# A change to a kernel

A Trainium2 kernel in raw Bass for eight cores. Each change is traced through the code before it is run; then its result is given, and at the end why.

## The inputs

The reference program's inputs, by name, type and shape, before any split over the cores:

~~~text
L0_attn_x: float32 [2, 1024, 128]
L0_attn_Wq: float32 [128, 128]
L0_attn_Wk: float32 [128, 128]
L0_attn_Wv: float32 [128, 128]
L0_attn_Wo: float32 [128, 128]
L0_attn_b_o: float32 [128]
L0_attn_rel_k_emb: float32 [65, 8]
L0_attn_rel_v_emb: float32 [65, 8]
L0_ffn_ln1_g: float32 [128]
L0_ffn_ln1_b: float32 [128]
L0_ffn_ln2_g: float32 [128]
L0_ffn_ln2_b: float32 [128]
L0_ffn_Wq: float32 [128, 128]
L0_ffn_bq: float32 [128]
L0_ffn_Wk: float32 [128, 128]
L0_ffn_bk: float32 [128]
L0_ffn_Wv: float32 [128, 128]
L0_ffn_bv: float32 [128]
L0_ffn_Wp: float32 [128, 128]
L0_ffn_bp: float32 [128]
L0_ffn_gate_W: float32 [128, 8]
L0_ffn_gate_b: float32 [8]
L0_ffn_exp_W1: float32 [8, 128, 512]
L0_ffn_exp_b1: float32 [8, 512]
L0_ffn_exp_W2: float32 [8, 512, 128]
L0_ffn_exp_b2: float32 [8, 128]
L1_attn_ln1_g: float32 [128]
L1_attn_ln1_b: float32 [128]
L1_attn_Wq: float32 [128, 1024]
L1_attn_Wk: float32 [128, 1024]
L1_attn_Wv: float32 [128, 1024]
L1_attn_Wo: float32 [1024, 128]
L1_attn_ln2_g: float32 [128]
L1_attn_ln2_b: float32 [128]
L1_attn_Wf1: float32 [128, 512]
L1_attn_Wf2: float32 [512, 128]
L1_ffn_W: float32 [128, 128]
L1_ffn_Wp: float32 [32, 128]
L1_ffn_bp: float32 [32]
L1_ffn_sim: float32 [32, 4]
L1_ffn_temp: float32 [1]
L1_ffn_Wd0: float32 [1, 128]
L1_ffn_Wu0: float32 [128, 1]
L1_ffn_Wd1: float32 [2, 128]
L1_ffn_Wu1: float32 [128, 2]
L1_ffn_Wd2: float32 [4, 128]
L1_ffn_Wu2: float32 [128, 4]
L1_ffn_Wd3: float32 [8, 128]
L1_ffn_Wu3: float32 [128, 8]
~~~

## The kernel

This version passes the check below. Parts that the changes do not touch are left out, as marked.

~~~python
from contextlib import ExitStack
import numpy as np
import concourse.bass as bass
import concourse.mybir as mybir
F32 = mybir.dt.float32
F32R = mybir.dt.float32r
BF16 = mybir.dt.bfloat16
U32 = mybir.dt.uint32
ALU = mybir.AluOpType
ACT = mybir.ActivationFunctionType
AX = mybir.AxisListType
P = 128
CORES = 8
BATCH, S, D = 2, 1024, 128
PER_BATCH = CORES // BATCH
T = S
NT = T // P
NS = S // P
H, DK = 16, 8
HEADS = 2 * H
FIRST_R = 12
REL = 32
NREL = 2 * REL + 1
WIN = P + 2 * REL
E, HID = 8, 512
LH, LD = 16, 64
# ... lines 27 to 31 left out
BANK = 512
QUAD = BANK // P
NCH = T // BANK
OWN = S // PER_BATCH // P
PRIOR = NS - OWN
RING = 4
EPS = 1e-5
MASKED = -1e38
LEAST = -3e38
# ... lines 41 to 54 stand in the diff
                  ("router_b", PROJ), ("temp", 1), ("slots", E), ("place", PER_BATCH + PRIOR)]:
    ROWS[_name] = (_at, _n)
# ... lines 57 to 67 left out
for _name, _n in [("l_q", LH * LD), ("l_k", LH * LD), ("l_v", LH * LD), ("l_o", LH * LD), ("f1", DF),
                  ("f2", DF), ("base", D), ("router", PROJ), ("down", RSUM)]:
    MATS1[_name] = (_at, _n)
# ... lines 71 to 77 stand in the diff
PAIR_TERMS = ((0, 0), (1, 0), (0, 1))
RGROUPS = [(0, 6), (6, 11), (11, 16)]
def chained(eng, sem, start=0):
    done = [0]
    def link(ins):
        done[0] += 1
        ins.then_inc(sem, 1)
        eng.wait_ge(sem, start + done[0])
    link.done = done
# ... lines 87 to 91 left out
def is_relative(n):
    return FIRST_R <= n < FIRST_R + H
def head_of(n):
    return n - FIRST_R if is_relative(n) else n if n < FIRST_R else n - H
# ... lines 96 to 101 left out
def norm_stats_tensors(sb, tag, tiles=NT):
# ... lines 103 to 106 left out
def layer_norm(nc, dve, link, N, src, dst, var_ready, std_ready, turn, ready, tiles=NT):
# ... lines 108 to 134 left out
def norm_variances(nc, link, N, src, var_ready):
    tiles = N.shift.shape[1]
# ... lines 137 to 161 left out
def stage_normalize(nc, G, M):
    with ExitStack() as ctx:
        def sb(name, shape, dt=F32):
            return ctx.enter_context(nc.sbuf_tensor(name, shape, dt))
        def sem(name):
            return ctx.enter_context(nc.semaphore(f"n0_{name}"))
        N = twice_normed_tensors(sb, "n0", NT)
# ... lines 169 to 179 left out
        made = sem("made")
        shaped = sem("shaped")
# ... lines 182 to 187 left out
        def _(sp):
            sp.dma_start(G.xt[:, :, :], M.x.rearrange("(t p) d -> p t d", p=P)).then_inc(x_in, 16)
            sp.dma_start(G.cols[:, :], M.cols).then_inc(par_in, 16)
            sp.dma_start(G.rows[:, :], M.rows.partition_broadcast(P)).then_inc(par_in, 16)
# ... lines 192 to 194 left out
        def _(pool):
            nc.gpsimd.memset(G.zeros[:, :], 0.0).then_inc(made, 1)
            nc.gpsimd.memset(G.ident[:, :], 0.0).then_inc(made, 1)
# ... lines 198 to 207 stand in the diff
            nc.gpsimd.affine_select(out=G.mask_ij[:, :], in_=G.mask_ij[:, :], compare_op=ALU.is_ge, fill=MASKED,
                                    base=0, pattern=[[-1, P]], channel_multiplier=1).then_inc(shaped, 1)
            nc.gpsimd.affine_select(out=G.mask_ji[:, :], in_=G.mask_ji[:, :], compare_op=ALU.is_ge, fill=MASKED,
# ... lines 211 to 220 stand in the diff
            nc.gpsimd.affine_select(out=G.after_first[:, :], in_=G.after_first[:, :], compare_op=ALU.is_gt,
                                    fill=0.0, base=0, pattern=[[1, P]],
                                    channel_multiplier=-1).then_inc(shaped, 1)
        @block.vector
        def _(dve):
# ... lines 226 to 232 left out
            for c in range(NCH):
                dve.wait_ge(h1_turned, c + 1)
                nc.vector.tensor_scalar(G.h1T[:, c * BANK:(c + 1) * BANK], h1_ps[c][:, :], G.col("ln1_g"),
                                        G.col("ln1_b"), ALU.mult, ALU.add).then_inc(h1_kept, 1)
# ... lines 237 to 262 left out
def load_head(sp, G, M, n, parts=range(PIECES)):
    u, relative = n % RING, is_relative(n)
    q_array, k_arrays = (0, (1, 2)) if relative else (3, (4,))
    piece_size = P * S
    def rows(array, piece, step, count):
# ... lines 268 to 299 left out
def stage_project(nc, G, M):
    inv = 1.0 / float(np.sqrt(DK))
    with ExitStack() as ctx:
        def sb(name, shape, dt=F32):
            return ctx.enter_context(nc.sbuf_tensor(f"p_{name}", shape, dt))
        def sem(name):
            return ctx.enter_context(nc.semaphore(f"p_{name}"))
# ... lines 307 to 312 left out
        rel_sb = G.rel_sb
# ... lines 314 to 339 left out
        def _(sp):
# ... lines 341 to 350 left out
            sp.wait_ge(slot_ready, 4 + RING)
# ... lines 352 to 354 left out
        def _(pool):
            pool.wait_ge(rel_w_in, 32)
            nc.gpsimd.tensor_tensor(rel_w[:, :], rel_w[:, :], rel_w_first[:, :],
                                    ALU.subtract).then_inc(rel_w_ready, 1)
            nc.gpsimd.memset(G.q[:, :, :], 0.0).then_inc(slot_ready, 1)
            nc.gpsimd.memset(G.ks[:, :, :, :], 1.0).then_inc(slot_ready, 1)
            nc.gpsimd.memset(G.vs[:, :, :, :], 0.0).then_inc(slot_ready, 1)
            pool.wait_ge(slot_ready, 3)
# ... lines 363 to 370 stand in the diff
                nc.gpsimd.tensor_copy(G.rel_last[:, :, t], rel_sb[:, t, :, NREL - 1])
        @block.scalar
        def _(act):
            nc.scalar.mul(bq_scaled[:, :], G.col("bq"), inv).then_inc(bias_ready, 1)
            act.wait_ge(bias_ready, 1)
            for n, (kind, a, c) in enumerate(jobs):
                act.wait_ge(projected, n + 1)
                if kind == "proj":
                    cols = slice(c * BANK, (c + 1) * BANK)
# ... lines 380 to 382 left out
                else:
                    h0, h1 = RGROUPS[c]
                    nc.scalar.copy(rel_sb[:, a, h0:h1, :], proj_ps[n % RINGS][:, 0:(h1 - h0) * NREL].rearrange(
                        "p (h r) -> p h r", r=NREL)).then_inc(proj_kept, 1)
# ... lines 387 to 403 left out
        def _(pe):
            def job(n):
# ... lines 406 to 413 left out
                else:
# ... lines 415 to 417 left out
                    nc.tensor.matmul(ps[:, 0:(h1 - h0) * NREL], G.proj_r[:, 0, a * P:(a + 1) * P],
                                     rel_w[:, h0 * NREL:h1 * NREL], start=True, stop=True).then_inc(projected, 1)
# ... lines 420 to 432 left out
            for t in range(NT):
                project_values(t)
# ... lines 435 to 443 stand in the diff
    MAX_1_AT = 4
    SUMS_AT = 2
    NEAR_RING = 3
# ... lines 447 to 459 left out
    for n in range(HEADS):
        done = 0
        for j in range(NS):
            row = []
# ... lines 464 to 479 left out
    turn_of = {item: i for i, item in enumerate(a_order)}
# ... lines 481 to 484 left out
    with ExitStack() as ctx:
        def sb(name, shape, dt=F32):
            return ctx.enter_context(nc.sbuf_tensor(f"h_{name}", shape, dt))
        def sem(name):
            return ctx.enter_context(nc.semaphore(f"h_{name}"))
        q, ks, vs, rel = G.q, G.ks, G.vs, G.rel
        probs = sb("probs", [P, NS, S])
# ... lines 492 to 496 left out
        near = sb("near", [P, NEAR_RING, NS, WIN])
        win_sb = [sb(f"win{i}", [P, NS, WIN]) for i in range(2)]
# ... lines 499 to 505 stand in the diff
        b_ps = [ctx.enter_context(nc.psum_tensor(f"h_b_ps{i}", [P, S], F32)) for i in range(2)]
        o_ps = ctx.enter_context(nc.psum_tensor("h_o_ps", [P, 2, P], F32))
        max_in = [sem(f"max_in{i}") for i in range(RING)]
        values_ready = sem("values_ready")
# ... lines 510 to 513 left out
        a_used = sem("a_used")
        b_scored = sem("b_scored")
        exp_done = sem("exp_done")
        pv_done = sem("pv_done")
        sum_kept = sem("sum_kept")
        floor_ready = sem("floor_ready")
# ... lines 520 to 527 stand in the diff
        block = ctx.enter_context(nc.Block())
        @block.sync
        def _(sp):
            def maxima(n):
                sp.wait_ge(a_used, turn_of["max", n, 0] + 1)
                sp.dma_start(q[AROWS:SROWS, n % RING, :], neg_maxT[:, n % 2, :]).then_inc(max_in[n % RING], 16)
            def store_window(i):
                sp.wait_ge(win_kept, i * NS + NS)
                sp.dma_start(bass.AP(M.window.tensor, i * (S * WIN), [[WIN, P], [P * WIN, NS], [1, WIN]]),
                             win_sb[i % 2][:, :, :]).then_inc(win_stored[i % 2], 16)
# ... lines 538 to 543 left out
            for n in range(HEADS):
# ... lines 545 to 559 left out
                if n < NT:
                    sp.dma_start(bass.AP(M.rel.tensor, n * P * RROW + RPAD, [[RROW, P], [1, H * NREL]]),
                                 G.rel_sb[:, n, :, :].rearrange("p h r -> p (h r)")).then_inc(G.rel_stored, 16)
                if n == FIRST_R + H + 1:
                    for i in range(2):
                        sp.wait_ge(win_stored[i], 16 * (H // 2))
# ... lines 566 to 571 left out
        def _(pool):
            cut_link = chained(pool, cut_chain)
            def prepare(n):
# ... lines 575 to 581 stand in the diff
            def cut_array(a):
                if a:
                    pool.wait_ge(pieces_stored, 16 * a)
                cut_in_pieces(nc.gpsimd, cut_link, pieces, rest, G.proj_r[:, a, :]).then_inc(cut, 1)
            def zero_edges():
                pool.wait_ge(cut, 3)
                pool.wait_ge(pieces_stored, 16 * 3)
                for i in range(2):
# ... lines 590 to 607 stand in the diff
                    prepare(n + 3)
                if n in (0, 2, 4):
                    cut_array(n // 2)
# ... lines 611 to 616 stand in the diff
                head = head_of(n)
                if i == 0:
                    act.wait_ge(chain, n * 5 + 1)
                    if head == 0:
# ... lines 621 to 633 stand in the diff
                    act.wait_ge(b_scored, n * NS + j + 1)
                    if n >= 1:
                        act.wait_ge(pv_done, (n - 1) * NS + j + 1)
                    lo = 0 if is_relative(n) else j * P
                    nc.scalar.activation(probs[:, j, lo:S], b_ps[j % 2][:, lo:S], ACT.Exp).then_inc(exp_done, 1)
                    if is_relative(n):
# ... lines 640 to 645 stand in the diff
            def near_and_rest(i, lo, hi):
                first, end = max(lo, i * P - REL), min(hi, i * P + P + REL)
# ... lines 648 to 652 left out
            def max_piece(n, x):
# ... lines 654 to 659 left out
                else:
                    head = head_of(n)
# ... lines 662 to 678 left out
            def negate_max(n, step):
                row = neg_row[:, n % NEAR_RING, :]
# ... lines 681 to 698 left out
            def keep_turned(n):
                turn = turn_of["max", n, 0]
                dve.wait_ge(a_scored, turn + 1)
                if n >= 2:
                    dve.wait_ge(max_in[(n - 2) % RING], 16 * ((n - 2) // RING + 1))
                nc.vector.tensor_copy(neg_maxT[:, n % 2, :], a_ps[turn % A_BANKS][0:PIECES * NS, 0:P // 2].bitcast(
                    BF16)).then_inc(a_used, 1)
            def keep_out(n):
                turn = turn_of["sums", n, 0]
                dve.wait_ge(a_scored, turn + 1)
                att, w = (G.att, VCOLS) if is_relative(n) else (G.catt, DK + 1)
# ... lines 710 to 718 stand in the diff
                max_piece(n, x)
                if x < len(STEPS_AFTER) and n >= 2:
# ... lines 721 to 730 left out
            for n in range(HEADS):
                for j in range(NS):
                    for kind, m, x in beside[n, j]:
                        if kind == "piece":
                            find_max(m, x)
                        elif kind == "sums":
# ... lines 737 to 744 stand in the diff
            def free_bank(turn):
                if turn >= A_BANKS:
                    pe.wait_ge(a_used, turn - A_BANKS + 1)
                return a_ps[turn % A_BANKS]
            def score_piece(n, x):
                turn = turn_of["piece", n, x]
                i, hf, lo, hi = halves(n)[x]
                u, relative = n % RING, is_relative(n)
# ... lines 753 to 800 left out
                last.then_inc(b_scored, 1)
            def weigh_values(n, j):
# ... lines 803 to 815 stand in the diff
                turn = turn_of["sums", n, 0]
                pe.wait_ge(sum_kept, n + 1)
# ... lines 818 to 828 left out
            for n in range(HEADS):
                pe.wait_ge(max_in[n % RING], 16 * (n // RING + 1))
                for j in range(NS):
                    score_keys(n, j)
                    row, due = beside[n, j], range(weighed, weighed_after(n, j))
# ... lines 834 to 851 left out
def stage_combine_and_experts(nc, G, M):
    GROUPS = NT // QUAD
    CHUNKS = STRIPS * RCH
# ... lines 855 to 858 left out
    HC = HID // P
    work = [(e, c) for e in range(E - 2) for c in range(NCH)] + [(e, c) for c in range(NCH) for e in (E - 2, E - 1)]
    with ExitStack() as ctx:
        def sb(name, shape, dt=F32):
# ... lines 863 to 873 stand in the diff
        yr = G.v_rel[:, :, :, :].rearrange("p h t d -> p (h t d)").rearrange("p (t d) -> p t d", t=NT)
        yc = G.v_causal[:, :, :, :].rearrange("p h t d -> p (h t d)").rearrange("p (t d) -> p t d", t=NT)
        yT = sb("yT", [P, GROUPS, BANK])
        N = norm_stats_tensors(sb, "n")
# ... lines 878 to 903 left out
        norm_ps = [bank[3], bank[4]]
        logit_ps = bank[4]
# ... lines 906 to 911 stand in the diff
        mixed = sem("mixed")
        mixT_kept = sem("mixT_kept")
        mix_turned = sem("mix_turned")
        base_ready = sem("base_ready")
# ... lines 916 to 962 left out
        def finish(ops, link, c):
            tiles = slice(c * QUAD, (c + 1) * QUAD)
# ... lines 965 to 967 left out
        def _(sp):
# ... lines 969 to 989 left out
            for e in range(2, E):
                if e + 1 < E:
                    load_weights(e + 1)
                load_gate(e)
            sp.wait_ge(layer1_in, 16)
# ... lines 995 to 1006 stand in the diff
            for e in range(E):
                pool.wait_ge(weights_in[e % 2], 32 * (e // 2 + 1))
                if e >= 2:
                    pool.wait_ge(hidden, (e - 1) * NCH * HC)
# ... lines 1011 to 1014 left out
                for part in CUTS_AFTER.get(e, ()):
                    pool.wait_ge(layer1_in, 16)
                    size = 3 * LH * LD // CUTS
                    cols = slice(part * size, (part + 1) * size)
# ... lines 1019 to 1022 left out
        def _(act):
            def keep_turned(t):
                g, k = divmod(t, QUAD)
                for b in range(TURNS):
                    act.wait_ge(turned, t * TURNS + b + 1)
                    nc.scalar.copy(by_relT[0:CROWS, g, b * QUAD:(b + 1) * QUAD, k * P:(k + 1) * P],
                                   turn_ps[b][0:CROWS, :, :]).then_inc(turn_kept, 1)
# ... lines 1030 to 1037 left out
            def keep_r(g):
                act.wait_ge(r_turned, g + 1)
                act.wait_ge(c_done, GROUPS)
                nc.scalar.copy(yT[:, g, :], bank[7][:, :]).then_inc(rT_kept, 1)
            def b1(e, k):
                at = EXP_B1 + e * HC + k
                return G.cols[:, at:at + 1]
            def gelu(unit):
# ... lines 1046 to 1048 left out
                for k in range(HC):
                    act.wait_ge(hidden, unit * HC + k + 1)
                    if unit >= 1:
                        act.wait_ge(mid_cut, (unit - 1) * HC + k + 1)
# ... lines 1053 to 1063 stand in the diff
            keep_mix(0)
            keep_turned(QUAD + 1)
            keep_turned(QUAD + 2)
# ... lines 1067 to 1074 left out
            for c in range(NCH):
                act.wait_ge(gates_turned, c + 1)
                nc.scalar.copy(gatesT[:, c * BANK:(c + 1) * BANK], bank[6 + c % 2][0:E, :]).then_inc(gatesT_kept, 1)
            for unit in range(2, UNITS):
                gelu(unit)
            def silu(c):
                tiles = slice(c * QUAD, (c + 1) * QUAD)
# ... lines 1082 to 1091 left out
            nc.scalar.copy(G.h1T_pair[:, 0, 0:BANK], h1T[:, :]).then_inc(h1T_rounded, 1)
# ... lines 1093 to 1095 left out
        def _(dve):
            link = chained(dve, chain)
            def mixed_values(g):
                tiles = slice(g * QUAD, (g + 1) * QUAD)
                y = yr[:, tiles, :].rearrange("p t (h d) -> p h t d", d=DK)
                dve.wait_ge(mix_turned, g + 1)
                link(nc.vector.tensor_tensor(y, mix_ps.rearrange("p t (h d) -> p h t d", d=DK),
                                             G.att[:, :, tiles, 0:DK], ALU.add))
                nc.vector.tensor_tensor(y, y, inv_r[:, :, tiles].unsqueeze(3).to_broadcast([P, H, QUAD, DK]),
                                        ALU.mult).then_inc(yr_ready, 1)
            def keep_mixer(g):
# ... lines 1107 to 1116 stand in the diff
                tiles = slice(g * QUAD, (g + 1) * QUAD)
# ... lines 1118 to 1123 stand in the diff
                nc.vector.tensor_scalar(h2T[:, c * BANK:(c + 1) * BANK], norm_ps[c][:, :], G.col("ln2_g"),
                                        G.col("ln2_b"), ALU.mult, ALU.add).then_inc(h2T_kept, 1)
            mixed_values(0)
            for c in range(NCH):
                cols = slice(c * BANK, (c + 1) * BANK)
                dve.wait_ge(h2T_kept, c + 1)
                link(nc.vector.tensor_copy(h2T_pair[:, 0, cols], h2T[:, cols]))
                nc.vector.tensor_tensor(h2T_pair[:, 1, cols], h2T[:, cols], h2T_pair[:, 0, cols].bitcast(F32),
                                        ALU.subtract).then_inc(h2T_cut, 1)
# ... lines 1133 to 1158 left out
            slots = G.row("slots").unsqueeze(1).to_broadcast([P, NT, E])
# ... lines 1160 to 1172 left out
            def add_back(c):
                dve.wait_ge(turned_back, c + 1)
                tiles = G.x2[:, c * QUAD:(c + 1) * QUAD, :]
                nc.vector.tensor_tensor(tiles, tiles, quad[4 + c], ALU.add
                                        ).then_inc(added, 1)
            for unit in range(UNITS):
# ... lines 1179 to 1188 left out
                cols = slice(c * BANK, (c + 1) * BANK)
# ... lines 1190 to 1207 left out
            nc.vector.tensor_tensor(G.h1T_pair[:, 1, 0:BANK], h1T[:, :], G.h1T_pair[:, 0, 0:BANK].bitcast(F32),
                                    ALU.subtract)
            norm_variances(nc, link, G.N2, G.xt[:, QUAD:NT, :], var_ready)
        @block.tensor
# ... lines 1212 to 1218 stand in the diff
                    if t and k == 0:
                        pe.wait_ge(turn_kept, (t - 1) * TURNS + b + 1)
                    at = m // RCH * SROW + CHUNK_AT[m % RCH]
                    last = nc.tensor.transpose(turn_ps[b][0:CROWS, k, :], flat[:, at:at + CROWS], G.ident[:, :])
# ... lines 1223 to 1244 left out
            def turn_c(g):
                pe.wait_ge(yc_ready, 1)
                for k in range(QUAD):
                    last = nc.tensor.transpose(c_ps[g][:, k, :], yc[:, g * QUAD + k, :], G.ident[:, :])
                last.then_inc(c_turned, 1)
# ... lines 1250 to 1314 left out
                last.then_inc(turned_back, 1)
# ... lines 1316 to 1325 stand in the diff
            turn(3)
            mix(0)
# ... lines 1328 to 1373 left out
def stage_linear_attention(nc, G, M):
# ... lines 1375 to 1378 left out
    PAIRS = LH // 2
    VA = LD + 1
    HP = PAIRS // 2
# ... lines 1382 to 1424 left out
        before = [j for j in order[:order.index(job)] if j[0] != "st" and bank_of(j) == bank_of(job)]
# ... lines 1426 to 1428 left out
    with ExitStack() as ctx:
        def sb(name, shape, dt=F32):
            return ctx.enter_context(nc.sbuf_tensor(f"l_{name}", shape, dt))
        def sem(name):
            return ctx.enter_context(nc.semaphore(f"l_{name}"))
        N = G.N2
# ... lines 1435 to 1444 left out
        att = sb("att", [P, OWN, PAIRS, 2, LD])
# ... lines 1446 to 1498 left out
        def _(act):
            for job in order:
# ... lines 1501 to 1507 left out
                elif kind == "h1":
                    act.wait_ge(shift_ready, 1)
                    for t in range(PRIOR, NS):
                        at = t - QUAD
# ... lines 1512 to 1516 left out
                elif kind == "v":
# ... lines 1518 to 1521 left out
                    if t < PRIOR:
                        at = PER_BATCH + t
# ... lines 1524 to 1557 left out
        def _(dve):
# ... lines 1559 to 1562 left out
            for job in order:
# ... lines 1564 to 1608 left out
                elif kind == "logit":
# ... lines 1610 to 1622 left out
                    link(nc.vector.tensor_tensor(pick[:, :, :], G.row("slots")[:, 0:NE1].unsqueeze(1).to_broadcast(
                        [P, OWN, NE1]), top_slot[:, :].unsqueeze(2).to_broadcast([P, OWN, NE1]), ALU.is_equal))
# ... lines 1625 to 1629 left out
                    at = 0
# ... lines 1631 to 1640 left out
                elif kind == "num":
# ... lines 1642 to 1654 left out
                    sums = src[:, 0:HP * VA].rearrange("p (h d) -> p h d", d=VA)
# ... lines 1656 to 1666 left out
        def _(pe):
# ... lines 1668 to 1673 left out
            for job in order:
# ... lines 1675 to 1686 left out
                elif kind in ("k", "v"):
# ... lines 1688 to 1690 left out
                    at = MATS1[f"l_{kind}"][0] + g * BANK
# ... lines 1692 to 1704 left out
                elif kind == "s":
                    a, g, i = job[1] // 4, job[1] // 2 % 2, job[1] % 2
                    pe.wait_ge(dve_kept, count(dve_jobs, ("qk", 4 + 2 * g + 1)))
                    rows, cols = slice(i * LD, (i + 1) * LD), slice(a * P, (a + 1) * P)
# ... lines 1709 to 1728 left out
                elif kind == "num":
# ... lines 1730 to 1734 left out
                    rows, cols = slice(i * LD, (i + 1) * LD), slice(a * P, (a + 1) * P)
# ... lines 1736 to 1787 left out
def stage_adapters(nc, G, M):
# ... lines 1789 to 1791 left out
    with ExitStack() as ctx:
        def sb(name, shape, dt=F32):
            return ctx.enter_context(nc.sbuf_tensor(f"a_{name}", shape, dt))
        def sem(name):
            return ctx.enter_context(nc.semaphore(f"a_{name}"))
        N = norm_stats_tensors(sb, "n", OWN)
# ... lines 1798 to 1800 left out
        mixer = sb("mixer", [P, OWN, D])
# ... lines 1802 to 1858 left out
def recurrent_block_kernel(nc, out, **ins):
    def scratch(name, shape, dt=F32):
        return nc.dram_tensor(name, shape, dt).ap()
    M = Named(**ins)
    M.out = out
    M.split = scratch("split", [5, PIECES, P, S], BF16)
    M.rel = scratch("rel", [S, RROW])
    M.gates = scratch("gates", [E, T])
    M.window = scratch("window", [H, S, WIN])
    with ExitStack() as ctx:
        def sb(name, shape, dt=F32):
            return ctx.enter_context(nc.sbuf_tensor(name, shape, dt))
        G = Named()
        G.stored = ctx.enter_context(nc.semaphore("out_stored"))
        G.xt = sb("xt", [P, NT, D])
        G.xn = sb("xn", [P, NT, D])
        G.mixer = sb("mixer", [P, NT, D])
        G.x2 = sb("x2", [P, NT, D])
# ... lines 1877 to 1888 stand in the diff
        G.col = lambda name: G.cols[:, COL[name]:COL[name] + 1]
        G.row = lambda name: G.rows[:, ROWS[name][0]:ROWS[name][0] + ROWS[name][1]]
        G.mat = lambda name: G.mats[:, MATS[name][0]:MATS[name][0] + MATS[name][1]]
        spare = over_next(nc, "results", [P, 2 * 3 * LH * LD], F32)
        G.qkv_pair = sb("qkv_pair", [P, 2, 3 * LH * LD], F32R)
        views, at = {}, 0
        for name, width in (("att", VCOLS), ("catt", DK + 1), ("v_rel", DK), ("v_causal", DK)):
            views[name] = spare[:, at:at + H * NS * width].rearrange("p (h t d) -> p h t d", h=H, t=NS)
            at += H * NS * width
        G.att, G.catt, G.v_rel, G.v_causal = (views[name] for name in ("att", "catt", "v_rel", "v_causal"))
# ... lines 1899 to 1904 stand in the diff
        G.h1T_pair = sb("h1T_pair", [P, 2, T], F32R)
        G.far = spare[:, 0:H * NS].rearrange("p (h t) -> p h t", h=H)
        G.rel_last = spare[:, H * NS:2 * H * NS].rearrange("p (h t) -> p h t", h=H)
        at = 2 * H * NS
        G.rv_w = spare[:, at:at + 2 * STRIPS * RCH * 32].rearrange("p (i m w) -> p i m w", i=2, w=32)
        G.N2 = twice_normed_tensors(sb, "n2", NT - QUAD)
        with ExitStack() as layer0:
            def sb0(name, shape, dt=F32):
                return layer0.enter_context(nc.sbuf_tensor(name, shape, dt))
            G.loaded = [layer0.enter_context(nc.semaphore(f"loaded{i}")) for i in range(RING)]
            G.rel_stored = layer0.enter_context(nc.semaphore("rel_stored"))
            G.rel_loaded = [layer0.enter_context(nc.semaphore(f"rel_loaded{i}")) for i in range(RING)]
            G.rv_in = layer0.enter_context(nc.semaphore("rv_in"))
            G.rv_ready = layer0.enter_context(nc.semaphore("rv_ready"))
            G.by_rel_in = [layer0.enter_context(nc.semaphore(f"by_rel_in{i}")) for i in range(NT // 2)]
            with ExitStack() as heads:
                def sbh(name, shape, dt=F32):
                    return heads.enter_context(nc.sbuf_tensor(name, shape, dt))
# ... lines 1923 to 1941 left out
def layout(inputs, core):
    batch, part = divmod(core, PER_BATCH)
    f = lambda name: np.asarray(inputs[name])
    chunks = lambda w: w.reshape(-1, P, w.shape[-1]).transpose(1, 0, 2).reshape(P, -1)
# ... lines 1946 to 1952 stand in the diff
    mats = [f("L0_attn_Wq").T, f("L0_attn_Wk").T, f("L0_attn_Wv").T, f("L0_attn_Wo").T, f("L0_ffn_Wq"),
            f("L0_ffn_Wk"), f("L0_ffn_Wv"), f("L0_ffn_Wp"), f("L0_ffn_gate_W")]
    mats1 = [f("L1_attn_Wq"), f("L1_attn_Wk"), f("L1_attn_Wv"), chunks(f("L1_attn_Wo")), f("L1_attn_Wf1"),
             chunks(f("L1_attn_Wf2")), f("L1_ffn_W").T, f("L1_ffn_Wp").T,
             np.concatenate([f(f"L1_ffn_Wd{i}") for i in range(NE1)], 0).T]
    rk_block = np.zeros((H, DK, H, NREL), np.float32)
    rk_block_first = np.zeros((H, DK, H, NREL), np.float32)
    rv_strips = np.zeros((P, STRIPS, RCH, H // STRIPS, DK), np.float32)
# ... lines 1961 to 1968 stand in the diff
        rk_block_first[h, :, h, :] = np.broadcast_to(rk[0][:, None], (DK, NREL))
    return {
        "x": f("L0_attn_x")[batch],
        "cols": np.stack(cols, 1), "rows": np.concatenate(rows), "mats": np.concatenate(mats, 1),
# ... lines 1973 to 1991 left out
~~~

## The check

Each version is built for the chip and then run in the instruction-level simulator with its race detector on. The run must end, and the outputs must be finite and agree with the reference within bounds. A version can fail by a data race, a semaphore race, a deadlock, NaN or inf, wrong values, a read of memory that it has not written, or a refusal by the build. The simulator fills memory that was never written with NaN and refuses most reads of bytes that still belong to an earlier tile.

## Change 1, to the kernel above

~~~diff
--- before.py
+++ after.py
@@ -41,14 +41,18 @@
 PIECES = 3
 AROWS = 96
 SROWS = AROWS + PIECES
-VCOLS = DK + 1 + NS
+BLOCK = 32
+CUMULATED = 2 * P // BLOCK
+VCOLS = DK + 1 + CUMULATED
 RPAD = P
 RROW = RPAD + H * NREL
 COLS = ["ln1_g", "ln1_b", "ln2_g", "ln2_b", "bq", "bk", "rk_first", "rk_last",
         "l1_ln1_g", "l1_ln1_b", "l1_ln2_g", "l1_ln2_b"]
 COL = {name: n for n, name in enumerate(COLS)}
 EXP_B1 = len(COLS)
-NCOLS = EXP_B1 + E * HID // P
+TAIL_COL = EXP_B1 + E * HID // P
+TAIL = REL - 1
+NCOLS = TAIL_COL + TAIL
 ROWS = {}
 _at = 0
 for _name, _n in [("b_o", D), ("bv", D), ("bp", D), ("gate_b", E), ("rv_first", D),
@@ -71,7 +75,8 @@
     _at += _n
 NMATS1 = _at
 STRIPS = 4
-SROW = H // STRIPS * NREL
+KEPT = 2 * REL
+SROW = H // STRIPS * KEPT
 RCH = (SROW + P - 1) // P
 CROWS = (SROW + RCH - 1) // RCH
 CHUNK_AT = [min(c * CROWS, SROW - CROWS) for c in range(RCH)]
@@ -198,10 +203,9 @@
             nc.gpsimd.memset(G.identb[:, :], 0.0).then_inc(made, 1)
             nc.gpsimd.memset(G.mask_ij[:, :], 0.0).then_inc(made, 1)
             nc.gpsimd.memset(G.mask_ji[:, :], 0.0).then_inc(made, 1)
-            for m in (G.causal01[:, :], G.far_sign[:, 0:P - REL], G.before_last[:, :], G.after_first[:, :]):
+            for m in (G.causal01[:, :], G.before_last[:, :], G.after_first[:, :]):
                 nc.gpsimd.memset(m, 1.0).then_inc(made, 1)
-            nc.gpsimd.memset(G.far_sign[:, P - REL:P], 0.0).then_inc(made, 1)
-            pool.wait_ge(made, 10)
+            pool.wait_ge(made, 8)
             for m in (G.ident, G.identb):
                 nc.gpsimd.affine_select(out=m[:, :], in_=m[:, :], compare_op=ALU.not_equal, fill=1.0, base=0,
                                         pattern=[[-1, P]], channel_multiplier=1).then_inc(shaped, 1)
@@ -211,10 +215,6 @@
                                     base=0, pattern=[[1, P]], channel_multiplier=-1).then_inc(shaped, 1)
             nc.gpsimd.affine_select(out=G.causal01[:, :], in_=G.causal01[:, :], compare_op=ALU.is_ge, fill=0.0,
                                     base=0, pattern=[[1, P]], channel_multiplier=-1).then_inc(shaped, 1)
-            for cols, fill in ((slice(0, P - REL), 0.0), (slice(P - REL, P), -1.0)):
-                nc.gpsimd.affine_select(out=G.far_sign[:, cols], in_=G.far_sign[:, cols], compare_op=ALU.is_ge,
-                                        fill=fill, base=cols.start, pattern=[[1, cols.stop - cols.start]],
-                                        channel_multiplier=-1).then_inc(shaped, 1)
             nc.gpsimd.affine_select(out=G.before_last[:, :], in_=G.before_last[:, :], compare_op=ALU.is_gt,
                                     fill=0.0, base=0, pattern=[[-1, P]],
                                     channel_multiplier=1).then_inc(shaped, 1)
@@ -363,8 +363,9 @@
             nc.gpsimd.memset(G.vs[:, :, :, DK:VCOLS], 1.0).then_inc(slot_ready, 1)
             pool.wait_ge(slot_ready, 4)
             for u in range(RING):
-                nc.gpsimd.affine_select(out=G.vs[:, u, :, DK + 1:VCOLS], in_=G.vs[:, u, :, DK + 1:VCOLS],
-                                        compare_op=ALU.is_ge, fill=0.0, base=-P, pattern=[[P, NS], [-P, NS]],
+                marks = G.vs[:, u, :, DK + 1:VCOLS].rearrange("p (c i) k -> p c i k", i=2)
+                nc.gpsimd.affine_select(out=marks, in_=marks, compare_op=ALU.is_ge, fill=0.0, base=-BLOCK,
+                                        pattern=[[0, NS // 2], [P, 2], [-BLOCK, CUMULATED]],
                                         channel_multiplier=1).then_inc(slot_ready, 1)
             for t in range(NT):
                 pool.wait_ge(proj_kept, kept_after[len(jobs) - (NT - t - 1) * len(RGROUPS) - 1])
@@ -435,9 +436,16 @@
                 for n in rest[t * len(rest) // NT:(t + 1) * len(rest) // NT]:
                     job(n)
 def load_by_rel(sp, G, M, t):
-    sp.dma_start(G.rel_sb[:, t, :, 0:NREL - 1],
-                 bass.AP(M.window.tensor, t * P * WIN, [[WIN + 1, P], [S * WIN, H], [1, NREL - 1]])
+    sp.dma_start(G.by_rel[:, t, :, 1:KEPT],
+                 bass.AP(M.window.tensor, t * P * WIN + 1, [[WIN + 1, P], [S * WIN, H], [1, KEPT - 1]])
                  ).then_inc(G.by_rel_in[t // 2], 16)
+def mask_tail(pool, nc, G, k, tail):
+    tiles = slice(2 * k, 2 * k + 2)
+    pool.wait_ge(G.by_rel_in[k], 32)
+    return nc.gpsimd.tensor_tensor(
+        tail.rearrange("p (h r) -> p h r", r=TAIL),
+        G.by_rel[:, tiles, :, KEPT - TAIL:KEPT].rearrange("p t h r -> p (t h) r"),
+        G.cols[:, TAIL_COL:TAIL_COL + TAIL].unsqueeze(1).to_broadcast([P, 2 * H, TAIL]), ALU.mult)
 def stage_attention(nc, G, M):
     A_BANKS = 3
     MAX_AT = 1
@@ -499,7 +507,8 @@
         pieces = win_sb[0][:, :, :].rearrange("p j w -> p (j w)").bitcast(BF16).rearrange(
             "p (c s) -> p c s", c=PIECES)
         rest = win_sb[1][:, :, :].rearrange("p j w -> p (j w)")[:, 0:S]
-        far_sb = G.mixer
+        vs_before = G.mixer[:, :, :].rearrange("p t d -> p (t d)").rearrange("p (u j w) -> p u j w", u=RING, j=NS)
+        vs_beyond = G.x2[:, :, :].rearrange("p t d -> p (t d)").rearrange("p (u j w) -> p u j w", u=RING, j=NS)
         exp_of_0 = sb("exp_of_0", [P, 1])
         sumT = sb("sumT", [P, 2, P])
         a_ps = [ctx.enter_context(nc.psum_tensor(f"h_a_ps{i}", [P, BANK], F32)) for i in range(A_BANKS)]
@@ -520,8 +529,8 @@
         win_kept = sem("win_kept")
         edges_zero = sem("edges_zero")
         win_stored = [sem(f"win_stored{i}") for i in range(2)]
-        far_masked = sem("far_masked")
-        far_summed = sem("far_summed")
+        slots_zero = sem("slots_zero")
+        slots_ready = sem("slots_ready")
         cut = sem("cut")
         cut_chain = sem("cut_chain")
         pieces_stored = sem("pieces_stored")
@@ -575,7 +584,11 @@
                 if n >= RING:
                     pool.wait_ge(pv_done, (n - RING + 1) * NS)
                 values = G.v_rel if is_relative(n) else G.v_causal
-                nc.gpsimd.tensor_copy(vs[:, n % RING, :, 0:DK], values[:, head_of(n), :, :]).then_inc(values_ready, 1)
+                if n == FIRST_R:
+                    pool.wait_ge(slots_ready, 2)
+                for slots in (vs, vs_before, vs_beyond) if is_relative(n) else (vs,):
+                    nc.gpsimd.tensor_copy(slots[:, n % RING, :, 0:DK], values[:, head_of(n), :, :]
+                                          ).then_inc(values_ready, 1)
                 if is_relative(n):
                     pool.wait_ge(G.rel_loaded[n % RING], 16 * (head_of(n) // RING + 1))
                     fill_far(nc.gpsimd, G, n, chained(pool, pool_chain, head_of(n) * 4)).then_inc(rel_ready, 1)
@@ -590,18 +603,17 @@
                     nc.gpsimd.memset(win_sb[i][:, 0, 0:REL], 0.0).then_inc(edges_zero, 1)
                     nc.gpsimd.memset(win_sb[i][:, NS - 1, WIN - REL:WIN], 0.0).then_inc(edges_zero, 1)
                 pool.wait_ge(edges_zero, 4)
-            def mask_far(i):
-                pool.wait_ge(win_kept, i * NS + NS)
-                if i >= 1:
-                    pool.wait_ge(far_summed, i)
-                nc.gpsimd.tensor_tensor(far_sb[:, :, :], win_sb[i % 2][:, :, 2 * REL:WIN],
-                                        G.far_sign[:, :].unsqueeze(1).to_broadcast([P, NS, P]), ALU.mult
-                                        ).then_inc(far_masked, 1)
+            def shape_slots():
+                for slots in (vs_before, vs_beyond):
+                    nc.gpsimd.memset(slots[:, :, :, :], 0.0).then_inc(slots_zero, 1)
+                pool.wait_ge(slots_zero, 2)
+                nc.gpsimd.memset(vs_before[:, :, :, DK], 1.0).then_inc(slots_ready, 1)
+                nc.gpsimd.memset(vs_beyond[:, :, :, DK:VCOLS], 1.0).then_inc(slots_ready, 1)
             for n in range(3):
                 prepare(n)
             for n in range(HEADS):
-                if is_relative(n - 1):
-                    mask_far(head_of(n - 1))
+                if n == 1:
+                    shape_slots()
                 if n + 3 == FIRST_R:
                     zero_edges()
                 if n + 3 < HEADS:
@@ -611,6 +623,9 @@
             pool.wait_ge(G.rv_in, 32)
             nc.gpsimd.tensor_tensor(G.rv_w[:, 0, :, :], G.rv_w[:, 0, :, :], G.rv_w[:, 1, :, :],
                                     ALU.subtract).then_inc(G.rv_ready, 1)
+            pool.wait_ge(pv_done, (FIRST_R + H) * NS)
+            for k, tail in enumerate(G.tails[0:2]):
+                mask_tail(pool, nc, G, k, tail)
         @block.scalar
         def _(act):
             def weigh_window(n, i):
@@ -621,13 +636,21 @@
                         act.wait_ge(edges_zero, 4)
                     if head >= 2:
                         act.wait_ge(win_stored[head % 2], 16 * (head // 2))
-                        act.wait_ge(far_masked, head - 1)
                 w0, w1 = REL if i == 0 else 0, WIN - REL if i == NS - 1 else WIN
                 nc.scalar.activation(win_sb[head % 2][:, i, w0:w1], near[:, head % NEAR_RING, i, w0:w1], ACT.Exp,
                                      bias=neg_row[:, n % NEAR_RING, i:i + 1]).then_inc(win_kept, 1)
             def keep_sums(n):
                 act.wait_ge(pv_done, n * NS + NS)
                 nc.scalar.copy(sumT[:, :, :], o_ps[:, :, :]).then_inc(sum_kept, 1)
+            def place_far():
+                act.wait_ge(a_used, turn_of["sums", FIRST_R + H - 1, 0] + 1)
+                for b in range(P // BLOCK):
+                    rows = slice(b * BLOCK, (b + 1) * BLOCK)
+                    for i in range(2):
+                        nc.scalar.copy(
+                            G.far[rows, :, :].rearrange("p h (c i) -> p h c i", i=2)[:, :, :, i],
+                            G.att[rows, :, :, DK + 1 + i * P // BLOCK + b].rearrange("p h (c i) -> p h c i", i=2)[
+                                :, :, :, i])
             nc.scalar.activation(exp_of_0[:, :], G.zeros[:, 0:1], ACT.Exp)
             for n in range(HEADS):
                 for j in range(NS):
@@ -640,6 +663,8 @@
                         weigh_window(n, j)
                     if j == 0 and n >= 1:
                         keep_sums(n - 1)
+                    if (n, j) == (FIRST_R + H, NS - 1):
+                        place_far()
             keep_sums(HEADS - 1)
         @block.vector
         def _(dve):
@@ -710,9 +735,6 @@
                 nc.vector.tensor_copy(att[:, head_of(n), :, :].rearrange("p (c h) d -> p c h d", h=2),
                                       a_ps[turn % A_BANKS][:, 0:2 * P].rearrange("p (h c d) -> p c h d", h=2, d=32)[
                                           :, :, :, 0:w]).then_inc(a_used, 1)
-            def sum_far(n):
-                dve.wait_ge(far_masked, n + 1)
-                nc.vector.tensor_reduce(G.far[:, n, :], far_sb[:, :, :], AX.X, ALU.add).then_inc(far_summed, 1)
             nc.vector.memset(part_max[:, :, :, :], LEAST).then_inc(floor_ready, 1)
             dve.wait_ge(floor_ready, 1)
             def find_max(n, x):
@@ -737,8 +759,6 @@
                             keep_out(m)
                         elif kind == "max":
                             keep_turned(m)
-                    if j == 4 and is_relative(n - 1):
-                        sum_far(head_of(n - 1))
             keep_out(HEADS - 1)
         @block.tensor
         def _(pe):
@@ -803,13 +823,14 @@
                 relative = is_relative(n)
                 pe.wait_ge(exp_done, n * NS + j + 1)
                 if j == 0:
-                    pe.wait_ge(values_ready, n + 1)
+                    pe.wait_ge(values_ready, sum(3 if is_relative(m) else 1 for m in range(n + 1)))
                     if n >= 1:
                         pe.wait_ge(sum_kept, n)
                 for c in range(0 if relative else j // 2, NS // 2):
                     a, b = max(2 * c * P, 0 if relative else j * P), 2 * (c + 1) * P
+                    slots = vs if not relative or j // 2 == c else vs_before if j // 2 < c else vs_beyond
                     last = nc.tensor.matmul(o_ps[32 * c:32 * (c + 1), :, :].rearrange("p h q -> p (h q)")[
-                        :, a - 2 * c * P:2 * P], vs[:, n % RING, j, :], probs[:, j, a:b], start=(j == 0),
+                        :, a - 2 * c * P:2 * P], slots[:, n % RING, j, :], probs[:, j, a:b], start=(j == 0),
                                             stop=(j == (NS - 1 if relative else 2 * c + 1)), skip_group_check=True)
                 last.then_inc(pv_done, 1)
             def turn_sums(n):
@@ -863,11 +884,12 @@
             return ctx.enter_context(nc.sbuf_tensor(f"e_{name}", shape, dt))
         def sem(name):
             return ctx.enter_context(nc.semaphore(f"e_{name}"))
-        by_rel, rv_w = G.rel_sb, G.rv_w
+        by_rel, rv_w = G.by_rel, G.rv_w
         by_relT = over_next(nc, "e_by_relT", [CROWS, GROUPS, CHUNKS, BANK], F32)
         mid = sb("mid", [P, HC, BANK])
         mid_pair = sb("mid_pair", [P, 2, 2, HC, BANK], F32R)
-        sb("rest_of_by_relT", [P, GROUPS * CHUNKS * BANK - 5 * HC * BANK])
+        tails = [*G.tails[0:2], *(sb(f"tail{i}", [P, 2 * H * TAIL])[:, :] for i in range(2))]
+        near_far = sb("near_far", [P, 2, 2 * H])
         inv_r = sb("inv_r", [P, H, NS])
         inv_c = sb("inv_c", [P, H, NS])
         mixT = sb("mixT", [P, BANK])
@@ -906,6 +928,7 @@
         mixT_ps, mix_ps = bank[5], quad[6]
         c_ps = [quad[4], quad[7]]
         r_ps = quad[7]
+        tails_masked = sem("tails_masked")
         far_placed = sem("far_placed")
         turned = sem("turned")
         turn_kept = sem("turn_kept")
@@ -995,12 +1018,10 @@
         @block.gpsimd
         def _(pool):
             link = chained(pool, cut_chain)
-            for t in range(NT):
-                nc.gpsimd.tensor_tensor(by_rel[:, t, :, NREL - 1], G.far[:, :, t], G.att[:, :, t, DK + 1 + t],
-                                        ALU.add).then_inc(far_placed, 1)
-                if t == 1:
-                    nc.gpsimd.tensor_tensor(G.xn[:, :, :], G.xn[:, :, :], G.row("bp").unsqueeze(1).to_broadcast(
-                        [P, NT, D]), ALU.add).then_inc(base_ready, 1)
+            mask_tail(pool, nc, G, 2, tails[2]).then_inc(tails_masked, 1)
+            nc.gpsimd.tensor_tensor(G.xn[:, :, :], G.xn[:, :, :], G.row("bp").unsqueeze(1).to_broadcast(
+                [P, NT, D]), ALU.add).then_inc(base_ready, 1)
+            mask_tail(pool, nc, G, 3, tails[3]).then_inc(tails_masked, 1)
             def cut_pair(w, pair):
                 link(nc.gpsimd.tensor_copy(pair[:, 0, :], w))
                 return nc.gpsimd.tensor_tensor(pair[:, 1, :], w, pair[:, 0, :].bitcast(F32), ALU.subtract)
@@ -1053,11 +1074,9 @@
                     nc.scalar.activation(mid[:, k, :], bank[k][:, :], ACT.Gelu, bias=b1(e, k)).then_inc(hidden_kept, 1)
                     act.wait_ge(hidden_kept, unit * HC + k + 1)
                     nc.scalar.copy(mid_pair[:, unit % 2, 0, k, :], mid[:, k, :]).then_inc(mid_rounded, 1)
-            keep_turned(0)
-            keep_turned(1)
             for g in range(GROUPS):
                 keep_c(g)
-            for t in range(2, QUAD):
+            for t in range(QUAD):
                 keep_turned(t)
             layer_norm_root(nc, act, N, var_ready, std_ready, 1)
             keep_turned(QUAD)
@@ -1107,10 +1126,23 @@
                 dve.wait_ge(r_done, g + 1)
                 nc.vector.tensor_tensor(G.mixer[:, g * QUAD:(g + 1) * QUAD, :], r_ps, G.row("b_o").unsqueeze(
                     1).to_broadcast([P, QUAD, D]), ALU.add).then_inc(r_kept, 1)
+            def place_far(k):
+                if k >= 2:
+                    dve.wait_ge(tails_masked, k - 1)
+                link(nc.vector.tensor_reduce(near_far[:, k % 2, :], tails[k].rearrange("p (h r) -> p h r", r=TAIL),
+                                             AX.X, ALU.add))
+                nc.vector.tensor_tensor(by_rel[:, 2 * k:2 * k + 2, :, 0],
+                                        G.far[:, :, 2 * k:2 * k + 2].rearrange("p h t -> p t h"),
+                                        near_far[:, k % 2, :].rearrange("p (t h) -> p t h", t=2), ALU.subtract
+                                        ).then_inc(far_placed, 1)
             link(nc.vector.reciprocal(inv_c[:, :, :], G.catt[:, :, :, DK]))
             nc.vector.tensor_tensor(yc.rearrange("p t (h d) -> p h t d", d=DK), G.catt[:, :, :, 0:DK],
                                     inv_c[:, :, :].unsqueeze(3).to_broadcast([P, H, NS, DK]), ALU.mult
                                     ).then_inc(yc_ready, 1)
+            place_far(0)
+            place_far(1)
+            dve.wait_ge(far_placed, 2)
+            place_far(2)
             nc.vector.reciprocal(inv_r[:, :, :], G.att[:, :, :, DK])
             dve.wait_ge(base_ready, 1)
             for g in range(GROUPS):
@@ -1118,6 +1150,7 @@
                 dve.wait_ge(c_done, g + 1)
                 last = nc.vector.tensor_tensor(G.x2[:, tiles, :], c_ps[g], G.xn[:, tiles, :], ALU.add)
             link(last)
+            place_far(3)
             layer_norm(nc, dve, link, N, G.x2, h2, var_ready, std_ready, 1, h2_ready)
             for c in range(NCH):
                 dve.wait_ge(h2_turned, c + 1)
@@ -1212,7 +1245,7 @@
         def _(pe):
             def turn(t):
                 pe.wait_ge(G.by_rel_in[t // 2], 32)
-                pe.wait_ge(far_placed, t + 1)
+                pe.wait_ge(far_placed, t // 2 + 1)
                 flat = by_rel[:, t, :, :].rearrange("p h r -> p (h r)")
                 for m in range(CHUNKS):
                     b, k = divmod(m, QUAD)
@@ -1316,10 +1349,10 @@
             def stay_warm(count):
                 for _ in range(count):
                     nc.tensor.matmul(bank[1][:, :], G.ident[:, :], G.mats[:, 0:BANK], start=True, stop=True)
+            for g in range(GROUPS):
+                turn_c(g)
             turn(0)
             turn(1)
-            for g in range(GROUPS):
-                turn_c(g)
             turn(2)
             for g in range(GROUPS):
                 project_c(g)
@@ -1877,12 +1910,12 @@
         G.cols = sb("cols", [P, NCOLS])
         G.rows = sb("rows", [P, NROWS])
         G.mats = sb("mats", [P, NMATS])
+        G.tails = [tensor[:, :, :].rearrange("p t d -> p (t d)")[:, 0:2 * H * TAIL] for tensor in (G.mixer, G.x2)]
         G.ident = sb("ident", [P, P])
         G.identb = sb("identb", [P, P], BF16)
         G.mask_ij = sb("mask_ij", [P, P], BF16)
         G.mask_ji = sb("mask_ji", [P, P], BF16)
         G.causal01 = sb("causal01", [P, P])
-        G.far_sign = sb("far_sign", [P, P])
         G.before_last = sb("before_last", [P, P])
         G.after_first = sb("after_first", [P, P])
         G.zeros = sb("zeros", [P, P])
@@ -1899,6 +1932,7 @@
         by_distance = sb("by_distance", [P, NT * H * NREL])
         G.rel_sb = by_distance[:, :].rearrange("p (t h r) -> p t h r", t=NT, h=H)
         G.mats1 = by_distance[:, 0:NMATS1]
+        G.by_rel = by_distance[:, 0:NT * H * KEPT].rearrange("p (t h r) -> p t h r", t=NT, h=H)
         G.after_mats1 = by_distance[:, NMATS1:NT * H * NREL]
         G.mat1 = lambda name: G.mats1[:, MATS1[name][0]:MATS1[name][0] + MATS1[name][1]]
         spare = over_next(nc, "small", [P, 2 * T], F32)
@@ -1946,7 +1980,8 @@
     rk, rv = f("L0_attn_rel_k_emb"), f("L0_attn_rel_v_emb")
     cols = [f("L0_ffn_ln1_g"), f("L0_ffn_ln1_b"), f("L0_ffn_ln2_g"), f("L0_ffn_ln2_b"), f("L0_ffn_bq"),
             f("L0_ffn_bk"), np.tile(rk[0], H), np.tile(rk[-1], H), f("L1_attn_ln1_g"), f("L1_attn_ln1_b"),
-            f("L1_attn_ln2_g"), f("L1_attn_ln2_b"), *f("L0_ffn_exp_b1").reshape(-1, P)]
+            f("L1_attn_ln2_g"), f("L1_attn_ln2_b"), *f("L0_ffn_exp_b1").reshape(-1, P),
+            *(np.arange(P) % BLOCK + np.arange(KEPT - TAIL, KEPT)[:, None] >= KEPT).astype(np.float32)]
     rows = [f("L0_attn_b_o"), f("L0_ffn_bv"), f("L0_ffn_bp"), f("L0_ffn_gate_b"), np.tile(rv[0], H),
             f("L1_ffn_bp"), f("L1_ffn_temp"), np.arange(E, dtype=np.float32),
             (np.arange(PER_BATCH) == part).astype(np.float32), (np.arange(PRIOR) < part * OWN).astype(np.float32)]
@@ -1961,8 +1996,8 @@
     rv_strips_first = np.zeros((P, STRIPS, RCH, H // STRIPS, DK), np.float32)
     for c, at in enumerate(CHUNK_AT):
         for row in range(0 if c == 0 else CHUNK_AT[c - 1] + CROWS, at + CROWS):
-            head, distance = divmod(row, NREL)
-            rv_strips[row - at, :, c, head] = rv[distance]
+            head, distance = divmod(row, KEPT)
+            rv_strips[row - at, :, c, head] = rv[distance or NREL - 1]
             rv_strips_first[row - at, :, c, head] = rv[0]
     for h in range(H):
         rk_block[h, :, h, :] = rk.T
~~~

### Trace

1. Hunks in order.
   - Constants: BLOCK 32, CUMULATED 8, VCOLS 8+1+8 = 17 (unchanged), TAIL_COL 12+32 = 44, TAIL 31, NCOLS 75.
   - KEPT 64, SROW 4·64 = 256, RCH 2, CROWS 128, CHUNK_AT [0, 128].
   - Normalize: `far_sign` gone, `made` wait 10 → 8.
   - Project: marks in `G.vs` reshaped.
   - `load_by_rel` fills columns 1..63 of the compact `G.by_rel`; new `mask_tail`.
   - Attention: `vs_before` over `G.mixer`, `vs_beyond` over `G.x2`; `slots_zero`, `slots_ready`; `prepare` makes three copies; `mask_far` and `sum_far` gone; ACT `place_far`; Pool tails at the end; new `values_ready` count; stationary operand choice.
   - Combine: `tails`, `near_far`, `tails_masked`, DVE `place_far`, `far_placed` per pair, reordered turns, no `rest_of_by_relT`.
   - Host: tail mask columns, strips of 64.

2. `made` count: zeros, ident, identb, mask_ij, mask_ji give 5, and three ones give 3, total 8. That equals the wait. No printed line waits on `shaped`, which loses two increments; a total in lines 226 to 232 cannot be seen.

3. Marks: is each column right? The fill is 0 where −32 + p + 128i − 32k < 0. For i=0, k=0, p≥32 stays one; for i=1, k=7, the value is p−128, always negative, so all zero. Column k marks keys at pair position ≥ 32(k+1). The operand `p c i k` is 4 × 2 × 8 and the pattern has three entries of 4, 2, 8. The shapes agree.

4. Operand choice, key tile j, query pair c. At j=0: c=0 uses `vs`, c=1..3 `vs_before` (marks zero, column DK one). At j=3: c=0 `vs_beyond`, c=1 `vs`, c=2,3 before. At j=7: c=0..2 beyond, c=3 `vs`. Column DK sums every key in all three. The views have 1024/(4·8) = 32 columns, matching the 32 output partitions. `start=(j == 0)` is untouched. Causal heads always use `vs`.

5. Who writes the new slots before the PE reads them? `shape_slots` at Pool n=1 zeroes both and waits `slots_zero` 2, since the two later memsets overlap those bytes. `prepare(12)`, issued at n=9, waits `slots_ready` 2 before its copies, and the PE waits their increments. For n=12 the sum is 12+3 = 15; n=27 gives 12+48 = 60; n=28 gives 61. The Pool increments in the same order: 12 single ones, then threes. `prepare(16)` waits `pv_done` 13·8 = 104, which is head 12 finished with slot 0. Reuse is safe in all three buffers.

6. Removed waits. `far_masked` guarded `win_sb` against the Pool's read, and that read is gone; the store is still guarded by `win_stored`. `far_summed` guarded `far_sb`, also gone. The Pool lost its wait on `win_kept`, but `prepare` carries its own `pv_done` wait.

7. ACT `place_far` at (28, 7): can its wait on `sums` of head 27 deadlock? That turn needs `sum_kept` 28, which comes from `keep_sums(27)` at (28, 0), earlier on ACT. SUMS_AT is 2, so the turn should lie beside j=2 of head 28. The order list itself is left out, but j=7 leaves room. `a_used` is incremented by DVE completions, so all `G.att` heads have landed. Column: `i * P // BLOCK` is 0 or 4, giving DK+1+4i+b. Both sides are [32, 16, 4], starting at partitions 0, 32, 64, 96. `G.far` occupies floats 0..127 of its area and `rel_last` 128..255, so there is no overlap.

8. The arithmetic of far. A query at 32B+s gets keys at position ≥ 32(B+1), that is key−query ≥ 32−s. The wanted set is ≥ 32, window index 64. The excess is indexes 64−s..63, at most 31 of them, within 33..63. The host mask is s + r ≥ 64 for r in 33..63, exactly that set. Beyond the last key the window edge is zeroed. The first index drops out because the weights are rv[r]−rv[0]; column 0 now carries the far sum and `rv[distance or NREL-1]` gives it rv[64]. The values agree.

9. `mask_tail` in attention: the Pool waits `pv_done` 28·8 = 224, so the PE has finished reading `vs_before` and `vs_beyond`; heads 28..31 read only `vs`. Writing 992 of 1024 floats of `mixer` and `x2` is then ordered. It waits `by_rel_in[0]` and `[1]` at 32, two loads each. Whether tiles 0..3 are loaded by this stage's SP at n=29 is in lines 566 to 571, left out. `by_rel` tile t covers floats 1024t.., crossing `rel_sb` tiles; the store waits there are unseen too.

10. DVE in combine. `place_far(0)` uses `near_far` slot 0, the reduce is linked, then the subtract gives `far_placed` 1. `place_far(1)` uses slot 1. The wait for `far_placed` 2 precedes `place_far(2)`, closing reuse of slot 0, and of slot 1 for `place_far(3)`. `place_far(2)` waits `tails_masked` 1 and `place_far(3)` waits 2. Shapes: [P, 2, 16] for destination, far and near_far; the tails are `(t h) r`, matching `t=2`. The `x2` add overwrites tails[1] only after the linked reduce of `place_far(1)`, and the `mixer` write is also later on DVE.

11. Does the reordering deadlock? PE: turn_c(0), turn_c(1), turn(0), turn(1), turn(2), project_c. ACT: keep_c twice, then keep_turned 0..3, the same relative order. turn(0) needs `far_placed` 1, turn(2) needs 2, neither depending on the PE. turn(6) needs 4, after both `c_done` waits, fed by project_c well before. `base_ready` follows `mask_tail(2)` on the Pool, which waits only for DMA.

12. Space: combine loses 2048 floats; the new tensors are 2·992 + 64 = 2048. Globally `cols` grows by 31 floats and `far_sign` frees 128. No growth.

13. `by_relT` is now 2·8·512 = 8192 floats, inside mid (2048) plus mid_pair (8192). Group 1 moved from float 6144 to 4096, and unit 0 of `mid_pair` covers 2048..6143. Would `gelu(0)` overwrite group 1 before `mix(1)` reads it? Previously unit 0 covered only group 0. The order of `gelu(0)` and `keep_mix(1)` lies in lines 1067 to 1074, left out, so nothing printed shows a conflict.

14. Transposes with CROWS=128 give 8 chunks per tile, last start 3·256+128 = 896, ending at 1024. The `turn_kept` count uses TURNS symbolically. Chunk rows 0..127 hold heads 0,1 and the next chunk heads 2,3 of a strip, as `divmod(row, KEPT)` says.

15. No printed line fails. The riskiest new access is the use of `mixer` and `x2` as value slots and then as tails; `pool.wait_ge(pv_done, (FIRST_R + H) * NS)` closes it. Residual doubt lies in the moved group 1 of `by_relT`, whose overlay order is unseen. The version should pass.

Verdict before the run: it passes the check (chance of passing: 77 in 100).

### Result

The version passed the check. It also gave the right result on a Trainium2 chip.

## Why change 1 passed

A near version failed with a data race:

~~~text
RaceCondition: Serialization hazard (Pool instruction with Q7 core 2 reading SBUF partitions 32-47 then Pool instruction with Q7 core 0 reading SBUF partitions 32-47): the earlier instruction is Pool instruction #203 and engine Pool is only synchronized with Pool instructions through #199 when the current instruction issues; two Q7 cores both reading, or both writing, the same 16 SBUF partitions at the same time can corrupt data and hang the Pool engine (seen on trn2 hardware). Make the Pool engine wait for the earlier instruction's completion before it issues the current one.
Earlier instruction:
[cut]
~~~

From that version to this one:

~~~diff
--- before.py
+++ after.py
@@ -610,13 +610,4 @@
                 nc.gpsimd.memset(vs_before[:, :, :, DK], 1.0).then_inc(slots_ready, 1)
                 nc.gpsimd.memset(vs_beyond[:, :, :, DK:VCOLS], 1.0).then_inc(slots_ready, 1)
-            def place_far():
-                pool.wait_ge(a_used, turn_of["sums", FIRST_R + H - 1, 0] + 1)
-                for b in range(P // BLOCK):
-                    rows = slice(b * BLOCK, (b + 1) * BLOCK)
-                    for i in range(2):
-                        nc.gpsimd.tensor_copy(
-                            G.far[rows, :, :].rearrange("p h (c i) -> p h c i", i=2)[:, :, :, i],
-                            G.att[rows, :, :, DK + 1 + i * P // BLOCK + b].rearrange("p h (c i) -> p h c i", i=2)[
-                                :, :, :, i])
             for n in range(3):
                 prepare(n)
@@ -633,5 +624,4 @@
             nc.gpsimd.tensor_tensor(G.rv_w[:, 0, :, :], G.rv_w[:, 0, :, :], G.rv_w[:, 1, :, :],
                                     ALU.subtract).then_inc(G.rv_ready, 1)
-            place_far()
             pool.wait_ge(pv_done, (FIRST_R + H) * NS)
             for k, tail in enumerate(G.tails[0:2]):
@@ -653,4 +643,13 @@
                 act.wait_ge(pv_done, n * NS + NS)
                 nc.scalar.copy(sumT[:, :, :], o_ps[:, :, :]).then_inc(sum_kept, 1)
+            def place_far():
+                act.wait_ge(a_used, turn_of["sums", FIRST_R + H - 1, 0] + 1)
+                for b in range(P // BLOCK):
+                    rows = slice(b * BLOCK, (b + 1) * BLOCK)
+                    for i in range(2):
+                        nc.scalar.copy(
+                            G.far[rows, :, :].rearrange("p h (c i) -> p h c i", i=2)[:, :, :, i],
+                            G.att[rows, :, :, DK + 1 + i * P // BLOCK + b].rearrange("p h (c i) -> p h c i", i=2)[
+                                :, :, :, i])
             nc.scalar.activation(exp_of_0[:, :], G.zeros[:, 0:1], ACT.Exp)
             for n in range(HEADS):
@@ -665,4 +664,6 @@
                     if j == 0 and n >= 1:
                         keep_sums(n - 1)
+                    if (n, j) == (FIRST_R + H, NS - 1):
+                        place_far()
             keep_sums(HEADS - 1)
         @block.vector
~~~

The place where it could most easily have broken is the far-sum copy by 32-row blocks: which engine runs it. In the passing version `place_far` uses `nc.scalar.copy`, and ScalarE has no Q7 cores.

The near version ran the same copies with `nc.gpsimd.tensor_copy` on Pool. The deciding rule is in the message: two Pool instructions not ordered by a completion wait or an explicit drain must not have different Q7 cores both reading, or both writing, the same 16 partitions. Cores count from the operand's start partition. With `rows` starting at 32, core 0 reads partitions 32-47. In an instruction starting at 0, core 2 reads them.

Pool was synchronized only through #199, and #203 was the earlier reader. The message does not name the pair. Likely it is the `rv_w` subtract against the `b = 1` copy, since the `b = 0` copies end at partition 31. The `a_used` wait follows a DVE increment, and `rv_ready` is raised but not waited for on Pool in the printed lines.

The Pool work this change leaves there uses operands starting at partition 0, so each core keeps its own partitions. On ACT, `act.wait_ge(a_used, turn_of["sums", FIRST_R + H - 1, 0] + 1)` orders the read of `G.att` after the last relative head's `keep_out`.

The trace in hindsight. The forecast was right. Step 7 decided it in part: it closed the `a_used` wait, the columns and the shapes of `place_far`, and noted starts "at partitions 0, 32, 64, 96". It never asked what those starts would mean on Pool, which is the risk the near run exposes, nor checked the starts of the new Pool operands.

The recounts hold: 8 for `made`, 15, 60 and 61 for `values_ready`, 104 and 224 for `pv_done`, 2048 floats lost and gained.

Steps 2, 7, 9 and 13 rested partly on left-out lines. The pass settles for the simulator the `shaped` total, the `sums` order, the loads of tiles 0 to 3 and the moved group 1 of `by_relT`.

To carry over. When copies over partition blocks such as 32 rows are added, check the engine: on Pool, an operand starting above partition 0 shifts which Q7 core touches which partitions, so neighbouring Pool instructions on those partitions need a completion wait, even for reads.
